# A change to a kernel

A Trainium2 kernel in raw Bass. Each change is traced through the code before it is run; then its result is given, and at the end why.

## The inputs

The reference program's inputs, by name, type and shape:

~~~text
x: float32 [64, 128, 128]
adj: float32 [64, 128, 128]
nodemask: bool [64, 128]
L0_gnn_W1: float32 [128, 128]
L0_gnn_b1: float32 [128]
L0_gnn_W2: float32 [128, 128]
L0_gnn_b2: float32 [128]
L0_gnn_eps: float32 [1]
L1_gnn_W: float32 [128, 256]
L1_gnn_b: float32 [128]
L2_gnn_weight: float32 [128, 128]
L2_gnn_bias: float32 [128]
L3_gnn_W1: float32 [256, 128]
L3_gnn_b1: float32 [128]
L3_gnn_W2: float32 [128, 128]
L3_gnn_b2: float32 [128]
L3_gnn_gamma: float32 [128]
L3_gnn_beta: float32 [128]
~~~

## The kernel

This version passes the check below. Parts that the changes do not touch are left out, as marked.

~~~python
import concourse.bass as bass
from concourse import mybir
from contextlib import ExitStack
from functools import partial
P = 128
B = 64
GROUP = 2
GROUPS = B // GROUP
SLOTS = 4
ROUNDS = GROUPS // SLOTS
PERIOD = 24.2
APART = PERIOD / SLOTS
AGES1 = 4
# ... lines 14 to 16 left out
ELL = 4
CSR = 2
SLOT_W = ELL * P
CSR_W = CSR * P
CAPACITY = CSR_W
CH = 384
TILES = CH // P
ALL_CHUNKS = -(-P * P // CH)
# ... lines 25 to 34 stand in the diff
    ALU = mybir.AluOpType
    ACT = mybir.ActivationFunctionType
    AX = mybir.AxisListType
    hh_s = nc.dram_tensor("hh_scratch", (GROUPS, P, GROUP * 2 * P), f32).ap()
    res_s = nc.dram_tensor("res_scratch", (GROUPS, P, GW), f32).ap()
    ot_s = nc.dram_tensor("ot_scratch", (GROUPS, P, GW), bf16).ap()
    ctx = ExitStack()
    with ctx:
        def sb(name, shape, dt=f32):
            return ctx.enter_context(nc.sbuf_tensor(name, shape, dt))
        def sem(name):
            return ctx.enter_context(nc.semaphore(name))
        front = sb("front", [P, FRONT_W])
        back = sb("back", [P, BACK_W])
        C = {n: front[:, i * P:(i + 1) * P] for i, n in enumerate(FRONT)}
# ... lines 50 to 55 stand in the diff
        minus = sb("minus", [P, GROUP])
        l2w = sb("l2w", [P, P])
        l2b = sb("l2b", [P, P])
        tri = sb("tri", [P, P], bf16)
        diff = sb("diff", [P, P], bf16)
        ones_b = sb("ones_b", [P, P], bf16)
        zeros = sb("zeros", [P, P])
        tq = sb("tq", [P, P], bf16)
        edge_i = sb("edge_i", [P, CH], i32)
        edge = sb("edge", [P, CH])
        edge1 = sb("edge1", [P, CH])
        edge7 = sb("edge7", [P, CSR_W])
        ident3 = sb("ident3", [P, ELL - 1, P], f32r)
        odd = sb("odd", [P, ELL - 1, P], bf16)
        place = sb("place", [P, ELL])
        listed_i = sb("listed_i", [P, CSR], i32)
        listed = sb("listed", [P, CSR])
        scaled_id = sb("scaled_id", [P, P])
        eps_col = sb("eps_col", [P, 1])
        mask8 = sb("mask8", [P, B], u8)
        mask = sb("mask", [P, B])
        diag = sb("diag", [P, B])
        seeds = sb("seeds", [P, 12])
        w2mean = sb("w2mean", [P, 1])
        w2c = sb("w2c", [P, P])
# ... lines 81 to 87 stand in the diff
        K4, K2 = range(SLOTS), range(2)
        def slots(name, width=P, dt=f32):
            return [sb(f"{name}{k}", [P, GROUP, width], dt) for k in K4]
        X, AT = slots("X"), slots("AT")
        A = slots("A")
# ... lines 93 to 98 left out
        t = [slots(f"t{l}_") for l in range(3)]
        xn = [slots(f"x{l + 1}_") for l in range(3)]
# ... lines 101 to 118 left out
        flaw = sb("flaw", [P, B + GROUPS], bf16)
# ... lines 120 to 135 left out
        S = [sb(f"S{q}", [P, GROUP, CSR_W], f32r) for q in K2]
        T = [sb(f"T{q}", [P, GROUP, CSR_W], f32r) for q in K2]
# ... lines 138 to 196 left out
        aS_ps = bank[4][:, 0:CH]
        aY_ps = bank[5][:, 0:CH].rearrange("p (t f) -> p t f", t=TILES)
        aO_ps = bank[7][:, 0:P]
        aoff_ps = bank[6][:, 0:B]
        def first_tiles(buf):
            return buf[:, 0:CH].rearrange("p (t f) -> p t f", t=TILES)
        def run(ap):
            return ap.rearrange("p a f -> p (a f)")
        aS, aT, abegun = run(S[0][:, :, :])[:, 0:CH], run(T[0][:, :, :])[:, 0:CH], run(begun[0][:, :, :])[:, 0:CH]
        aHu, aHl, apos = gHu[0][:, 0, :], gHl[0][:, 0, :], Qp[0][:, 0, :]
        aST, asq = ST[0][:, 0:TILES, :], sqE[0][:, 0:TILES, :]
        aWS, ayn, ahT = ym[0][:, 0, 0:TILES, :], yC[0][:, 0:TILES, :], hE[0][:, 0:CH]
        assum, aesd, aerstd = ssum[0][:, 0:TILES], esd[0][:, 0:TILES], erstd[0][:, 0:TILES]
# ... lines 210 to 215 stand in the diff
        s_diag = sem("diag_loaded")
        s_setp = sem("pool_setup_done")
        s_diff = sem("diagonal_of_diff")
        s_ident = sem("identities_placed")
        s_v = sem("vector_setup_steps")
        s_scaled = sem("scaled_identity_ready")
        s_bias = sem("biases_split")
        s_tables = sem("edge_tables_ready")
        s_center = sem("layer2_centered")
        x_loaded = [sem(f"x_loaded{k}") for k in K4]
        a_loaded = [sem(f"a_loaded{k}") for k in K4]
        at_loaded = [sem(f"at_loaded{k}") for k in K4]
# ... lines 228 to 235 left out
        s = {n: sem(n) for n in names}
        stored = [sem(f"group_stored{k}") for k in K4]
        ot_stored = [sem(f"ot_stored{k}") for k in K4]
        cnt_ready = sem("cnt_ready")
        count_psum = sem("count_psum")
        most_done = sem("most_done")
        off_ready = sem("off_ready")
        most_ready = sem("most_ready")
        got_loaded = [sem(f"got_loaded{q}") for q in K2]
        gh_loaded = [sem(f"gh_loaded{q}") for q in K2]
        gres_loaded = [sem(f"gres_loaded{q}") for q in K2]
# ... lines 247 to 251 left out
        b = {n: sem("u_" + n) for n in names3}
        out_stored = [sem(f"out_stored{q}") for q in K2]
# ... lines 254 to 259 left out
        a["stored"] = sem("graph_stored")
        def after(engine, name, n):
            engine.wait_ge(a[name], UNITS + n)
        SLOT_STORED = ROUNDS * 2 * 16 + 1
        def staggered(stages, r, counts, ages):
            times = [(at + APART * k, i, k) for i, (at, _) in enumerate(stages) for k in K4]
            for at, i, k in sorted((at % PERIOD, i, k) for at, i, k in times):
                age = int((stages[i][0] + APART * k) // PERIOD)
                assert age < AGES1
                if age in ages:
                    stages[i][1](k, r - age, counts[age][k])
        def count(r):
# ... lines 272 to 284 stand in the diff
                    for n in counts[age]:
                        engine.wait_ge(x_loaded[0], n)
                staggered(stages, r, counts, range(AGES1))
        def wait_past(engine, semaphore, n):
            if not isinstance(n, int) or n > 0:
                engine.wait_ge(semaphore, n)
        T3 = {"idx": 0, "T": 2.44, "spu": 3.82, "hs": 6.51, "beg": 7.08, "Qp": 7.27, "rows": 8.02, "spl": 8.21, "kS": 11.23, "V": 11.89,
              "g0": 12.34, "T2": 14.04, "r0": 14.78, "cols": 15.16, "gc": 15.34, "kST": 15.55, "g1": 15.81, "rc": 16.63, "r1": 17.9,
# ... lines 293 to 305 left out
        def passage(dense, edges, once=()):
            plan = [(at, 0, i, 0, stage) for i, (at, stage) in enumerate(once)]
# ... lines 308 to 312 left out
            for i, (at, stage) in enumerate(edges):
                for q in K2:
                    for p in range(AGES):
                        if p + int((at + PERIOD3 / 2 * q) // PERIOD3) < AGES:
                            u = 2 * p + q
                            then = PERIOD3 / 2 * u + at
# ... lines 319 to 321 left out
        def units(engine, stages, counted=()):
# ... lines 323 to 325 left out
            with engine.Fori(AGES, last) as p:
                counts = {d: engine.snap(2 * p + 1 + d) for d in range(-2 * AGES, 2)}
                for d in counted:
                    engine.wait_ge(s["a0_ready"], counts[d])
                flow(stages, p, counts.get, range(AGES))
            for late in range(AGES):
                flow(stages, last + late, constant(last + late), range(late, AGES))
        def every_graph(engine, body):
            with engine.Fori(0, GROUPS) as p:
                for h in K2:
                    body(p, h, p * 2 + h)
# ... lines 337 to 348 stand in the diff
                    load(X[k][:, :, :], x_d, SLOTS * (r + 1) + k, x_loaded[k])
            def next_at(k, r, n):
                if not is_last(r):
                    sp.wait_ge(s["sums_psum"], n)
                    sp.wait_ge(s["ai_done"], n)
                    sp.wait_ge(s["ot_ready"], n)
                    sp.wait_ge(s["unlike_done"], n)
                    load(AT[k][:, :, :], at_d, SLOTS * (r + 1) + k, at_loaded[k])
            def next_a(k, r, n):
                if not is_last(r):
                    sp.wait_ge(s["xT_psum"], n)
                    load(A[k][:, :, :], a_d, SLOTS * (r + 1) + k, a_loaded[k])
            def keep(buf, dst, ready, kept):
                def stage(k, r, n):
                    sp.wait_ge(s_const, 16)
                    sp.wait_ge(s[ready], n)
                    sp.dma_start(dst[bass.ds(SLOTS * r + k, 1), :, :].rearrange("o p c -> p (o c)"),
                                 run(buf[k][:, :, :])).then_inc(kept[k], 16)
                return stage
            def load_ot(u, q):
                sp.dma_start(run(gOT[q][:, :, :]), ot_s[bass.ds(u, 1), :, :].rearrange("o p c -> p (o c)")).then_inc(got_loaded[q], 16)
            def load_h(u, q):
                sp.dma_start(run(gH[q][:, :, :]), hh_s[bass.ds(u, 1), :, :].rearrange("o p c -> p (o c)")).then_inc(gh_loaded[q], 16)
            def load_res(u, q):
                sp.dma_start(run(gRES[q][:, :, :]), res_s[bass.ds(u, 1), :, :].rearrange("o p c -> p (o c)")).then_inc(gres_loaded[q], 16)
            def first_units():
                for q in K2:
                    sp.wait_ge(ot_stored[q], 17)
                    load_ot(q, q)
                for q in K2:
                    sp.wait_ge(stored[q], 33)
# ... lines 380 to 394 left out
            def store(q, u, count):
                sp.wait_ge(b["out_ready"], count())
                sp.dma_start(out_d[bass.ds(u * GROUP, GROUP), :, :].rearrange("g p f -> p g f"), y4[q][:, :, :]).then_inc(out_stored[q], 16)
            dense_stages = [(24.2, next_a), (25.28, next_x), (25.66, next_at), (26.27, keep(ot, ot_s, "ot_ready", ot_stored)),
# ... lines 399 to 403 left out
            for k in K4:
                sp.wait_ge(stored[k], SLOT_STORED)
                sp.wait_ge(ot_stored[k], ROUNDS * 16 + 1)
            sp.wait_ge(most_ready, 1)
            fullest = sp.value_load(most_i[0:1, 0:1], min_val=0, max_val=P * P)
            with sp.If(fullest > CAPACITY):
                for q in K2:
                    sp.wait_ge(out_stored[q], UNITS // 2 * 16 + 1)
                def load_adj(g):
                    sp.dma_start(aA[:, :], a_g[bass.ds(g, 1), :, :].rearrange("o p c -> p (o c)")).then_inc(a["A_loaded"], 16)
# ... lines 414 to 417 left out
                after(sp, "counted", B)
                def graph(p, h, g):
                    load_adj(g)
                    sp.dma_start(gH[0][:, h, :], hh_s[bass.ds(p, 1), :, h * 2 * P:(h + 1) * 2 * P].rearrange("o p c -> p (o c)")).then_inc(a["in_loaded"], 16)
                    sp.dma_start(aAT[:, :], at_g[bass.ds(g, 1), :, :].rearrange("o p c -> p (o c)")).then_inc(a["in_loaded"], 16)
                    sp.dma_start(gRES[0][:, h, :], res_s[bass.ds(p, 1), :, h * P:(h + 1) * P].rearrange("o p c -> p (o c)")).then_inc(a["res_loaded"], 16)
                    after(sp, "out_ready", g + 1)
                    sp.dma_start(out_d[bass.ds(g, 1), :, :].rearrange("o p c -> p (o c)"), ay4).then_inc(a["stored"], 16)
                every_graph(sp, graph)
                sp.wait_ge(a["stored"], 16 * B + 1)
            for q in K2:
# ... lines 429 to 469 stand in the diff
                nc.gpsimd.tensor_tensor(A0[k][:, :, :], A[k][:, :, :], spread_rows(scaled_id[:, :]), ALU.add).then_inc(s["a0_ready"], 1)
            def add_identity(k, r, n):
                pool.wait_ge(at_loaded[k], 16 * r + 16)
                wait_past(pool, s["gT_psum"], n - SLOTS)
                nc.gpsimd.tensor_tensor(AD[k][:, :, :], AT[k][:, :, :], spread_rows(ident[:, :]), ALU.add).then_inc(s["ai_done"], 1)
            def scale_adj(k, r, n):
                pool.wait_ge(s["ai_done"], n)
                pool.wait_ge(s["dis_ready"], n)
                nc.gpsimd.tensor_tensor(AD[k][:, :, :], AD[k][:, :, :], spread_cols(dis[:, k, :]), ALU.mult).then_inc(s["ad_ready"], 1)
            def mark_edges(k, r, n):
                pool.wait_ge(at_loaded[k], 16 * r + 16)
                pool.wait_ge(ot_stored[k], 16 * r + 1)
                nc.gpsimd.tensor_tensor(ot[k][:, :, :], AT[k][:, :, :], spread_rows(ident[:, :]), ALU.subtract).then_inc(s["ot_ready"], 1)
            def find_holes(k, r, n):
                pool.wait_ge(s_setp, 3)
                pool.wait_ge(s["sums_ready"], n)
                nc.gpsimd.tensor_scalar(hole[:, k, :], deg[:, k, :], -1.0, None, ALU.is_equal).then_inc(s["hole_found"], 1)
            def keep_counts(k, r, n):
                pool.wait_ge(s["hole_found"], n)
                nc.gpsimd.tensor_tensor(found[:, bass.ds(SLOTS * r + k, 1), :].rearrange("p o c -> p (o c)"), deg[:, k, :], hole[:, k, :], ALU.add).then_inc(s["found_ready"], 1)
            def guard_root(k, r, n):
                pool.wait_ge(s["dis0_done"], n)
                wait_past(pool, s["t2_done"], n - SLOTS)
                nc.gpsimd.tensor_tensor(dis[:, k, :], dis0[:, k, :], hole[:, k, :], ALU.subtract).then_inc(s["dis_ready"], 1)
            def negate_mean(k, r, n):
                pool.wait_ge(s["var1"], n)
                wait_past(pool, s["shift1"], n - SLOTS)
                nc.gpsimd.tensor_tensor(mean1[k][:, :], mv[1][k][:, :, 0], minus[:, :], ALU.mult).then_inc(s["mean1"], 1)
            def make_shift(k, r, n):
                pool.wait_ge(s["mean1"], n)
                pool.wait_ge(s["rstd1"], n)
                wait_past(pool, s["x2_ready"], n - SLOTS)
                nc.gpsimd.tensor_tensor(shift1[k][:, :], mean1[k][:, :], rstd[1][k][:, :], ALU.mult).then_inc(s["shift1"], 1)
            def add_bias2(k, r, n):
# ... lines 504 to 506 left out
                wait_past(pool, s["t2_done"], n - SLOTS)
                nc.gpsimd.tensor_tensor(xb[k][:, :, :], xn[1][k][:, :, :], spread_rows(l2b[:, :]), ALU.add).then_inc(s["xb_ready"], 1)
# ... lines 509 to 520 left out
            def add_ends(q, u, count):
                pool.wait_ge(gh_loaded[q], (u - q) * 8 + 16)
                wait_past(pool, b["HE1_psum"], count(2))
                nc.gpsimd.tensor_tensor(hs[q][:, :, :], gH[q][:, :, 0:P], gH[q][:, :, P:2 * P], ALU.add).then_inc(b["hs_ready"], 1)
            def add_halves(q, u, count):
                pool.wait_ge(b["ymE0_ready"], count())
                pool.wait_ge(b["ymE1_ready"], count())
                nc.gpsimd.tensor_tensor(half[:, :, :, :], ym[q][:, :, 0:2, :], ym[q][:, :, 2:4, :], ALU.add).then_inc(b["half_done"], 1)
            def add_pairs(q, u, count):
                pool.wait_ge(b["half_done"], count())
                wait_past(pool, b["tot_ready"], count(2))
                nc.gpsimd.tensor_tensor(accE[q][:, :, :], half[:, :, 0, :], half[:, :, 1, :], ALU.add).then_inc(b["accE_ready"], 1)
            def times_gamma(q, u, count):
                pool.wait_ge(b["tot_ready"], count())
                nc.gpsimd.tensor_tensor(tot[q][:, :, :], tot[q][:, :, :], spread_rows(C["gamma"]), ALU.mult).then_inc(b["gout_done"], 1)
            def add_residual(q, u, count):
# ... lines 537 to 539 left out
                nc.gpsimd.tensor_tensor(tout[q][:, :, :], tot[q][:, :, :], gRES[q][:, :, :], ALU.add).then_inc(b["tout_ready"], 1)
            def weights(q, u, count):
# ... lines 542 to 547 left out
                nc.gpsimd.tensor_tensor(wE[q][:, :], erstd[q][:, :], fits[:, bass.ds(u, 1), :].rearrange("p o d -> p (o d)"), ALU.mult).then_inc(b["wE_ready"], 1)
            def out_mean(q, u, count):
                pool.wait_ge(b["omv_ready"], count())
                wait_past(pool, b["oshift_ready"], count(2))
                nc.gpsimd.tensor_tensor(omean[q][:, :], omv[q][:, :, 0], minus[:, :], ALU.mult).then_inc(b["omean_ready"], 1)
            def out_shift(q, u, count):
                pool.wait_ge(b["omean_ready"], count())
                pool.wait_ge(b["orstd_done"], count())
                wait_past(pool, b["out_ready"], count(2))
                nc.gpsimd.tensor_tensor(oshift[q][:, :], omean[q][:, :], orstd[q][:, :], ALU.mult).then_inc(b["oshift_ready"], 1)
            dense_stages = [(3.9, add_scaled), (20.34, add_identity), (20.37, mark_edges), (26.78, find_holes), (28.51, keep_counts), (33.57, negate_mean),
# ... lines 559 to 565 stand in the diff
            fullest = pool.value_load(most_i[0:1, 0:1], min_val=0, max_val=P * P)
            with pool.If(fullest > CAPACITY):
                def graph(p, h, g):
                    after(pool, "in_loaded", 32 * g + 32)
                    nc.gpsimd.tensor_tensor(halves(aHu), halves(gH[0][:, h, :]), spread_rows(zeros[:, :]), ALU.add).then_inc(a["split_up"], 1)
                    after(pool, "split_up", g + 1)
                    nc.gpsimd.tensor_tensor(aHl, gH[0][:, h, :], aHu.bitcast(f32), ALU.subtract).then_inc(a["split_done"], 1)
                    nc.gpsimd.tensor_tensor(aATs[:, 0, :], aAT[:, :], zeros[:, :], ALU.add).then_inc(a["at_high"], 1)
# ... lines 574 to 576 left out
                    nc.gpsimd.tensor_tensor(aATs[:, 1, :], rest[:, :], zeros[:, :], ALU.add).then_inc(a["at_middle"], 1)
                    after(pool, "at_middle", g + 1)
                    nc.gpsimd.tensor_tensor(aATs[:, 2, :], rest[:, :], aATs[:, 1, :], ALU.subtract).then_inc(a["at_split"], 1)
                    after(pool, "O_ready", g + 1)
                    nc.gpsimd.tensor_tensor(agout, aosb, C["gamma"], ALU.mult).then_inc(a["gamma_done"], 1)
                    after(pool, "gamma_done", g + 1)
                    after(pool, "res_loaded", 16 * g + 16)
                    nc.gpsimd.tensor_tensor(atout, agout, gRES[0][:, h, :], ALU.add).then_inc(a["t_done"], 1)
# ... lines 585 to 594 stand in the diff
            act.wait_ge(s_setp, 2)
            def ln_std(layer):
                def stage(k, r, n):
                    act.wait_ge(s[f"var{layer}"], n)
                    nc.scalar.activation(std[layer][k][:, :], mv[layer][k][:, :, 1], ACT.Sqrt, bias=eps_col[:, 0:1]).then_inc(s[f"std{layer}"], 1)
                return stage
            def evict(src, dst, wait, done, func=ACT.Copy, **kw):
                def stage(k, r, n):
                    act.wait_ge(s[wait], n)
                    nc.scalar.activation(dst[k][:, :, :], src, func, **kw).then_inc(s[done], 1)
                return stage
            def root_rowsum(k, r, n):
                act.wait_ge(s["found_ready"], n)
                wait_past(act, s["dis0_done"], n - SLOTS)
                nc.scalar.activation(rsq[:, k, :], found[:, bass.ds(SLOTS * r + k, 1), :].rearrange("p o c -> p (o c)"), ACT.Sqrt, bias=ones_f[:, 0:1]).then_inc(s["rsq_ready"], 1)
            def keep_sums(k, r, n):
                wait_past(act, s["res_ready"], n - SLOTS)
                wait_past(act, s["found_ready"], n - SLOTS)
                wait_past(act, s["rdeg_ready"], n - SLOTS)
# ... lines 614 to 626 left out
            def keep_hh(k, r, n):
                act.wait_ge(stored[k], 32 * r + 1)
                act.wait_ge(s["hh_psum"], n)
                nc.scalar.activation(hh[k][:, :, :], hh_ps, ACT.Copy).then_inc(s["hh_ready"], 1)
            def store_ot(k, r, n):
                act.wait_ge(s["ot_ready"], n)
                act.dma_start(ot_s[bass.ds(SLOTS * r + k, 1), :, :].rearrange("o p c -> p (o c)"), run(ot[k][:, :, :])).then_inc(ot_stored[k], 16)
            def identities():
# ... lines 635 to 662 left out
            def hidden_ell(g):
                def stage(q, u, count):
                    act.wait_ge(b[f"HE{g}_psum"], count())
                    wait_past(act, b[f"YE{g}_psum"], count(1))
                    nc.scalar.activation(hE[g][:, :], HE_ps, ACT.Relu, bias=C["L3_b1"]).then_inc(b[f"hE{g}_ready"], 1)
                return stage
            def hidden_csr(q, u, count):
                act.wait_ge(b["HC_psum"], count())
                wait_past(act, b["YC_psum"], count(1))
                nc.scalar.activation(hC[:, :], run(HC_ps), ACT.Relu, bias=C["L3_b1"]).then_inc(b["hC_ready"], 1)
            def square_ell(g):
                def stage(q, u, count):
# ... lines 675 to 682 left out
            def spread(q, u, count):
# ... lines 684 to 687 left out
                nc.scalar.activation(esd[q][:, :], ssum[q][:, :], ACT.Sqrt, bias=eps_col[:, 0:1], scale=invp).then_inc(b["esd_ready"], 1)
            def out_std(q, u, count):
                act.wait_ge(b["omv_ready"], count())
                wait_past(act, b["orstd_done"], count(2))
                nc.scalar.activation(ostd[q][:, :], omv[q][:, :, 1], ACT.Sqrt, bias=eps_col[:, 0:1]).then_inc(b["ostd_ready"], 1)
            def apply_out(q, u, count):
                act.wait_ge(b["oshift_ready"], count())
                act.wait_ge(out_stored[q], (u - q) * 8 + 1)
                for g in K2:
                    last = nc.scalar.activation(y4[q][:, g, :], tout[q][:, g, :], ACT.Identity, bias=oshift[q][:, g:g + 1],
                                                scale=orstd[q][:, g:g + 1])
                last.then_inc(b["out_ready"], 1)
            dense_stages = [(6.13, keep_hT), (9.59, relu_u), (18.14, ln_std(0)), (22.88, keep_xT), (25.51, keep_sums), (26.81, keep_p), (29.16, root_rowsum),
                     (32.43, ln_std(1)), (34.71, apply1), (37.63, keep_gT), (44.5, ln_std(2)), (46.32, apply2), (51.26, keep_x3T),
                     (54.46, keep_hh)]
# ... lines 703 to 709 stand in the diff
            fullest = act.value_load(most_i[0:1, 0:1], min_val=0, max_val=P * P)
            with act.If(fullest > CAPACITY):
                def graph(p, h, g):
                    with act.Fori(0, ALL_CHUNKS) as c:
                        n = g * ALL_CHUNKS + c + 1
# ... lines 715 to 719 left out
                        nc.scalar.activation(ahT, aH_ps, ACT.Relu, bias=C["L3_b1"]).then_inc(a["hT_ready"], 1)
# ... lines 721 to 723 left out
                        nc.scalar.activation(aesd, assum, ACT.Sqrt, bias=eps_col[:, 0:1], scale=invp).then_inc(a["sd_ready"], 1)
# ... lines 725 to 729 left out
                    nc.scalar.activation(ostd[0][:, 0:1], omv[0][:, 0, 1:2], ACT.Sqrt, bias=eps_col[:, 0:1]).then_inc(a["ostd_ready"], 1)
                every_graph(act, graph)
        @block.vector
        def _(dve):
            step = [0]
            def then(ins):
# ... lines 736 to 765 stand in the diff
                nc.vector.tensor_scalar(b2mean[:, :], b2mean[:, :], invp, None, ALU.mult)
                then(nc.vector.tensor_scalar(w2mean[:, :], w2mean[:, :], invp, None, ALU.mult))
                nc.vector.tensor_scalar(row_out, row, b2mean[:, 0:1], None, ALU.subtract)
                then(nc.vector.tensor_scalar(matrix_out, matrix, w2mean[:, 0:1], None, ALU.subtract))
            def center_layer2():
                center(C["L2_b"], C["L2_W"], l2b[:, :], l2w[:, :])
                nc.vector.memset(seeds[:, 11:12], 0.0).then_inc(s_center, 1)
# ... lines 773 to 785 stand in the diff
                    for g in range(GROUP):
                        last = nc.vector.bn_stats(stats[layer][k][:, g, :], t[layer][k][:, g, :])
                    last.then_inc(s[f"stats{layer}"], 1)
                def ln_var(k, r, n):
                    dve.wait_ge(s_const, 16)
# ... lines 791 to 804 left out
            def find_flaws(k, r, n):
                dve.wait_ge(at_loaded[k], 16 * r + 16)
                wait_past(dve, s["unlike_done"], n - 2)
                nc.vector.scalar_tensor_tensor(run(unlike[k % 2][:, :, :]), flat(AT[k]), 1.0, flat(AT[k]), ALU.is_equal, ALU.not_equal,
                                               accum_out=flawed[:, bass.ds(SLOTS * r + k, 1)]).then_inc(s["unlike_done"], 1)
            def sum0(k, r, n):
                dve.wait_ge(x_loaded[k], 16 * r + 16)
# ... lines 812 to 816 left out
            def degrees(k, r, n):
                dve.wait_ge(s["sums_ready"], n)
                wait_past(dve, s["z_done"], n - SLOTS)
# ... lines 820 to 843 left out
            stats1, var1, rstd1, _ = layer_norm(1)
            stats2, var2, rstd2, _ = layer_norm(2)
# ... lines 846 to 886 left out
            def sums_ell(g):
                def stage(q, u, count):
# ... lines 889 to 900 left out
            def weigh_ell(g):
                def stage(q, u, count):
                    dve.wait_ge(b["wE_ready"], count())
                    wait_past(dve, b["half_done"], count(2))
                    nc.vector.tensor_tensor(ym[q][:, g, :, :], YE_ps[g], spread_last(wE[q][:, g * ELL:(g + 1) * ELL]), ALU.mult).then_inc(b[f"ymE{g}_ready"], 1)
                return stage
            def weigh_csr(q, u, count):
                dve.wait_ge(b["wE_ready"], count())
                wait_past(dve, b["O_psum"], count(2))
                nc.vector.tensor_tensor(yC[q][:, :, :], YC_ps, spread_last(wE[q][:, 2 * ELL:ROWS3]), ALU.mult).then_inc(b["yC_ready"], 1)
            def total(q, u, count):
# ... lines 912 to 914 left out
                nc.vector.tensor_tensor(tot[q][:, :, :], O_ps, accE[q][:, :, :], ALU.add).then_inc(b["tot_ready"], 1)
# ... lines 916 to 920 left out
            def out_var(q, u, count):
                dve.wait_ge(s_const, 16)
# ... lines 923 to 931 left out
                nc.vector.reciprocal(orstd[q][:, :], ostd[q][:, :]).then_inc(b["orstd_done"], 1)
            dense_stages = [(5.48, find_flaws), (14.94, sum0), (15.62, stats0), (16.57, var0), (19.4, rstd0), (20.43, apply0), (26.49, degrees), (27.21, sum1a),
                     (28.48, sum1b), (30.57, stats1), (31.6, inverse_root), (31.93, var1), (32.89, rstd1), (39.51, sum2),
                     (41.27, stats2), (42.85, var2), (44.78, rstd2)]
# ... lines 936 to 942 stand in the diff
            fullest = dve.value_load(most_i[0:1, 0:1], min_val=0, max_val=P * P)
            with dve.If(fullest > CAPACITY):
                nc.vector.tensor_scalar(edge1[:, :], edge[:, :], 1.0, None, ALU.add)
                def mark(n):
                    after(dve, "A_loaded", 16 * n)
                    nc.vector.tensor_scalar(nz[:, :], aA[:, :], 0.0, None, ALU.not_equal).then_inc(a["nz_done"], 1)
                    after(dve, "nz_done", n)
                with dve.Fori(0, B) as g:
                    mark(g + 1)
                    nc.vector.tensor_reduce(cntf[:, bass.ds(g, 1)], nz[:, :], AX.X, ALU.add).then_inc(a["counted"], 1)
                after(dve, "counted", B)
# ... lines 954 to 957 left out
                def graph(p, h, g):
# ... lines 959 to 961 left out
                    nc.vector.tensor_tensor_scan(rank[:, :], nz[:, :], zeros[:, :], 0.0, ALU.add, ALU.add).then_inc(a["rank_done"], 1)
                    after(dve, "rank_done", g + 1)
                    nc.vector.scalar_tensor_tensor(pos32[:, :], rank[:, :], goff[:, 0:1], nz[:, :], ALU.add, ALU.mult).then_inc(a["shifted"], 1)
                    with dve.Fori(0, ALL_CHUNKS) as c:
# ... lines 966 to 968 left out
                        nc.vector.tensor_scalar(abegun, edge[:, :], goff[:, 0:1], None, ALU.is_ge).then_inc(a["begun_ready"], 1)
# ... lines 970 to 975 left out
                        nc.vector.tensor_tensor(aWS, aM_ps, aST, ALU.mult).then_inc(a["WS_ready"], 1)
                        after(dve, "sq_ready", n)
                        nc.vector.tensor_reduce(assum, asq, AX.X, ALU.add).then_inc(a["ssum_ready"], 1)
# ... lines 979 to 982 left out
                        nc.vector.tensor_scalar(goff[:, :], goff[:, :], float(CH), None, ALU.subtract).then_inc(a["shifted"], 1)
                        after(dve, "O_psum", n)
                        nc.vector.tensor_tensor(acc[:, :], acc[:, :], aO_ps, ALU.add).then_inc(a["acc_done"], 1)
# ... lines 986 to 989 left out
                    dve.wait_ge(s_const, 16)
# ... lines 991 to 993 left out
                    nc.vector.reciprocal(orstd[0][:, 0:1], ostd[0][:, 0:1]).then_inc(a["orstd_done"], 1)
                    after(dve, "orstd_done", g + 1)
                    dve.wait_ge(a["stored"], 16 * g + 1)
                    nc.vector.tensor_scalar(ay4, atout, omv[0][:, 0, 0:1], orstd[0][:, 0:1], ALU.subtract, ALU.mult).then_inc(a["out_ready"], 1)
# ... lines 998 to 1005 stand in the diff
                for g in range(GROUP):
                    last = nc.tensor.matmul(out[:, g, :], lhs(g), rhs(g), start=bias is None,
                                            stop=bias is None or g == GROUP - 1)
                last.then_inc(s[done], 1)
            l3_w = back[:, P * BACK.index("L3_W1a"):P * (BACK.index("L3_W1a") + 2)]
            def hidden0(k, r, n):
                pe.wait_ge(s["a0_ready"], n)
                pe.wait_ge(x_loaded[k], 16 * r + 16)
# ... lines 1014 to 1019 stand in the diff
                wait_past(pe, s["sums_ready"], n - 1)
                pe.wait_ge(at_loaded[k], 16 * r + 16)
                for g in range(GROUP):
                    last = nc.tensor.matmul(sums_ps[:, g, :], AT[k][:, g, :], beta1[:, :], start=True, stop=True)
                last.then_inc(s["sums_psum"], 1)
            def mlp0b(k, r, n):
                if isinstance(r, int) and r == 0:
# ... lines 1027 to 1029 left out
                products(y_ps, lambda g: rT[k][:, g, :], lambda g: C["L0_W2"], "y_psum", bias=bias0)
# ... lines 1031 to 1037 left out
            def project1(k, r, n):
                if isinstance(r, int) and r == 0:
                    pe.wait_ge(s_const, 16)
# ... lines 1041 to 1100 left out
            def gather_ell(g):
                def stage(q, u, count):
# ... lines 1103 to 1135 left out
            def mlp_ell(g):
                def stage(q, u, count):
# ... lines 1138 to 1161 left out
            dense_stages = [(5.87, hidden0), (7.19, mlp0a), (12.19, mlp0b), (21.57, count_row), (22.18, turn1), (24.73, project1), (36.61, aggregate2),
# ... lines 1163 to 1210 left out
def kernel(x, adj, nodemask, L0_gnn_W1, L0_gnn_b1, L0_gnn_W2, L0_gnn_b2, L0_gnn_eps, L1_gnn_W, L1_gnn_b,
           L2_gnn_weight, L2_gnn_bias, L3_gnn_W1, L3_gnn_b1, L3_gnn_W2, L3_gnn_b2, L3_gnn_gamma, L3_gnn_beta):
    import numpy as np
    import concourse.bacc as bacc
    from concourse.bass_utils import run_bass_kernel_spmd
    x, adj = np.asarray(x), np.asarray(adj)
    def grouped(a):
        return np.ascontiguousarray(a.reshape(GROUPS, GROUP, P, P).transpose(0, 2, 1, 3).reshape(GROUPS, P, GW))
    adj_t = np.ascontiguousarray(adj.transpose(0, 2, 1))
    w1 = np.asarray(L1_gnn_W)
    w3 = np.asarray(L3_gnn_W1)
    def rows(*vectors):
# ... lines 1223 to 1243 stand in the diff
~~~

## The check

Each version is built for the chip and then run in the instruction-level simulator with its race detector on. The run must end, and the outputs must be finite and agree with the reference within bounds. A version can fail by a data race, a semaphore race, a deadlock, NaN or inf, wrong values, a read of memory that it has not written, or a refusal by the build. The simulator fills memory that was never written with NaN and refuses most reads of bytes that still belong to an earlier tile.

## Change 1, to the kernel above

~~~diff
--- before.py
+++ after.py
@@ -25,10 +25,10 @@
 LN_EPS = 1e-5
 FRONT = ["L0_W1", "L0_W2", "L0_b2"]
 BACK = ["L1_WaT", "L1_WbT", "L2_W", "L3_W1a", "L3_W1b", "L3_W2", "L1_b", "L2_b", "L3_b2", "gamma", "beta"]
-COLS = ["L0_b1", "L0_eps", "L3_b1"]
+COLS = ["L0_b1", "L3_b1"]
 FRONT_W = len(FRONT) * P + len(COLS)
 BACK_W = len(BACK) * P
-def gnn_stack(nc, x_d, a_d, at_d, mask_d, diag_d, front_d, back_d, a_g, at_g, out_d):
+def gnn_stack(nc, x_d, a_d, at_d, mask_d, diag_d, front_d, back_d, eps_d, a_g, at_g, out_d):
     f32, bf16, f16 = mybir.dt.float32, mybir.dt.bfloat16, mybir.dt.float16
     i32, u8 = mybir.dt.int32, mybir.dt.uint8
     f32r = mybir.dt.float32r
@@ -50,6 +50,7 @@
         C.update({n: back[:, i * P:(i + 1) * P] for i, n in enumerate(BACK)})
         for i, n in enumerate(COLS):
             C[n] = front[:, len(FRONT) * P + i:len(FRONT) * P + i + 1]
+        eps0 = sb("eps0", [P, 1])
         ident = sb("ident", [P, P])
         ones_f = sb("ones_f", [P, 1])
         beta1 = sb("beta1", [P, P + 1])
@@ -81,7 +82,7 @@
         b2mean = sb("b2mean", [P, 1])
         b2c = sb("b2c", [P, P])
         split = [sb(f"split{n}", [P, P]) for n in range(4)]
-        part = [sb(f"part{n}", [P, P], bf16) for n in range(9)]
+        part = [sb(f"part{n}", [P, P], bf16) for n in range(6)]
         bias0 = sb("bias0", [P, GROUP, P], bf16)
         bias1 = sb("bias1", [P, GROUP, P], bf16)
         bias3 = sb("bias3", [P, ELL, P], bf16)
@@ -210,6 +211,8 @@
         aosb, agout, atout, ay4 = accE[0][:, 0, :], tot[0][:, 0, :], tout[0][:, 0, :], y4[0][:, 0, :]
         aA, aAT, rest, nz = (hC[:, i * P:(i + 1) * P] for i in range(4))
         rank, pos32, acc, goff = sqC[:, 0, :], sqC[:, 1, :], sqC[:, 2, :], orstd[1][:, 0:1]
+        s_eps = sem("epsilon_loaded")
+        s_fill = sem("vector_fills_done")
         s_front = sem("first_constants_loaded")
         s_const = sem("const_loaded")
         s_mask = sem("mask_loaded")
@@ -272,13 +275,16 @@
             return [SLOTS * r + k + 1 for k in K4]
         def is_last(r):
             return isinstance(r, int) and r == ROUNDS - 1
-        def rounds(engine, stages, between={}, counted=()):
+        def rounds(engine, stages, once=(), counted=()):
             def all_counts(r):
                 return [count(r - age) for age in range(AGES1)]
-            for r in range(AGES1):
-                staggered(stages, r, all_counts(r), range(r + 1))
-                if r in between:
-                    between[r]()
+            plan = [(at, 0, i, 0, stage) for i, (at, stage) in enumerate(once)]
+            for i, (at, stage) in enumerate(stages):
+                for k in K4:
+                    for r in range(AGES1 - int((at + APART * k) // PERIOD)):
+                        plan.append((PERIOD * r + at + APART * k, 1, i, k, partial(stage, k, r, SLOTS * r + k + 1)))
+            for _, _, _, _, call in sorted(plan, key=lambda x: x[:4]):
+                call()
             with engine.Fori(AGES1, ROUNDS - 1) as r:
                 counts = [[engine.snap(n) for n in ns] for ns in all_counts(r)]
                 for age in counted:
@@ -337,12 +343,16 @@
         block = ctx.enter_context(nc.Block())
         @block.sync
         def _(sp):
-            sp.dma_start(front[:, :], front_d).then_inc(s_front, 16)
             def load(dst, src, group, sm):
                 sp.dma_start(dst.rearrange("p g f -> p (g f)"), src[bass.ds(group, 1), :, :].rearrange("o p c -> p (o c)")).then_inc(sm, 16)
-            for k in K4:
-                load(A[k][:, :, :], a_d, k, a_loaded[k])
-                load(X[k][:, :, :], x_d, k, x_loaded[k])
+            load(A[0][:, :, :], a_d, 0, a_loaded[0])
+            sp.dma_start(front[:, :], front_d).then_inc(s_front, 16)
+            load(A[1][:, :, :], a_d, 1, a_loaded[1])
+            sp.dma_start(back[:, :], back_d).then_inc(s_const, 16)
+            load(AT[0][:, :, :], at_d, 0, at_loaded[0])
+            load(A[2][:, :, :], a_d, 2, a_loaded[2])
+            load(A[3][:, :, :], a_d, 3, a_loaded[3])
+            load(AT[3][:, :, :], at_d, 3, at_loaded[3])
             def next_x(k, r, n):
                 if not is_last(r):
                     sp.wait_ge(s["t0_done"], n)
@@ -429,41 +439,30 @@
                 sp.wait_ge(out_stored[q], UNITS // 2 * 16 + 1)
         @block.gpsimd
         def _(pool):
-            nc.gpsimd.memset(zeros[:, :], 0.0)
-            nc.gpsimd.memset(ident[:, :], 0.0)
-            nc.gpsimd.memset(ones_b[:, :], 1.0)
+            nc.gpsimd.memset(eps_col[:, :], LN_EPS)
+            nc.gpsimd.memset(ones_f[:, :], 1.0)
+            nc.gpsimd.memset(minus[:, :], -1.0)
             nc.gpsimd.memset(tri[:, :], 1.0)
-            nc.gpsimd.memset(eps_col[:, :], LN_EPS)
-            nc.gpsimd.memset(bias0[:, :, :], 0.0)
-            nc.gpsimd.memset(bias1[:, :, :], 0.0)
-            nc.gpsimd.memset(bias3[:, :, :], 0.0)
-            nc.gpsimd.memset(ones_f[:, :], 1.0)
-            nc.gpsimd.memset(beta1[:, P:P + 1], 1.0)
-            nc.gpsimd.memset(minus[:, :], -1.0)
-            for i in range(ELL - 1):
-                nc.gpsimd.memset(odd[:, i, :], 2.0 * i + 1.0)
-            for i in range(ELL):
-                nc.gpsimd.memset(place[:, i:i + 1], float(i))
-            nc.gpsimd.memset(diff[:, :], 0.0).then_inc(s_setp, 1)
+            nc.gpsimd.memset(diff[:, :], 0.0)
+            nc.gpsimd.memset(ident[:, :], 0.0).then_inc(s_setp, 1)
             pool.wait_ge(s_setp, 1)
             nc.gpsimd.affine_select(out=ident[:, :], in_=ident[:, :], compare_op=ALU.not_equal, fill=1.0,
                                     base=0, pattern=[[-1, P]], channel_multiplier=1).then_inc(s_setp, 1)
+            nc.gpsimd.iota(edge_i[:, :], pattern=[[1, CH]], base=0, channel_multiplier=0)
+            nc.gpsimd.iota(listed_i[:, :], pattern=[[P, CSR]], base=0, channel_multiplier=1)
+            nc.gpsimd.affine_select(out=tri[:, :], in_=tri[:, :], compare_op=ALU.is_ge, fill=0.0,
+                                    base=-1, pattern=[[1, P]], channel_multiplier=-1)
+            nc.gpsimd.affine_select(out=diff[:, :], in_=diff[:, :], compare_op=ALU.not_equal, fill=1.0,
+                                    base=0, pattern=[[-1, P]], channel_multiplier=1).then_inc(s_diff, 1)
+            pool.wait_ge(s_diff, 1)
+            nc.gpsimd.affine_select(out=diff[:, :], in_=diff[:, :], compare_op=ALU.not_equal, fill=-1.0,
+                                    base=-1, pattern=[[-1, P]], channel_multiplier=1).then_inc(s_setp, 1)
             def spread_rows(row):
                 return row.unsqueeze(1).to_broadcast([P, GROUP, P])
             def spread_cols(ap):
                 return ap.unsqueeze(2).to_broadcast([P, GROUP, P])
             def halves(ap):
                 return ap.rearrange("p (a f) -> p a f", f=P)
-            def index_constants():
-                nc.gpsimd.iota(edge_i[:, :], pattern=[[1, CH]], base=0, channel_multiplier=0)
-                nc.gpsimd.iota(listed_i[:, :], pattern=[[P, CSR]], base=0, channel_multiplier=1)
-                nc.gpsimd.affine_select(out=tri[:, :], in_=tri[:, :], compare_op=ALU.is_ge, fill=0.0,
-                                        base=-1, pattern=[[1, P]], channel_multiplier=-1)
-                nc.gpsimd.affine_select(out=diff[:, :], in_=diff[:, :], compare_op=ALU.not_equal, fill=1.0,
-                                        base=0, pattern=[[-1, P]], channel_multiplier=1).then_inc(s_diff, 1)
-                pool.wait_ge(s_diff, 1)
-                nc.gpsimd.affine_select(out=diff[:, :], in_=diff[:, :], compare_op=ALU.not_equal, fill=-1.0,
-                                        base=-1, pattern=[[-1, P]], channel_multiplier=1).then_inc(s_setp, 1)
             pool.wait_ge(s_scaled, 1)
             def add_scaled(k, r, n):
                 pool.wait_ge(a_loaded[k], 16 * r + 16)
@@ -559,7 +558,7 @@
                      (34.21, make_shift), (34.26, guard_root), (35.9, scale_adj), (37.09, add_bias2), (48.2, residual)]
             edge_stages = [(T3["spl"], split_lower), (T3["hs"], add_ends), (T3["a1"], add_halves), (T3["a2"], add_pairs), (T3["gm"], times_gamma),
                       (T3["rs"], add_residual), (T3["w"], weights), (T3["om"], out_mean), (T3["sh"], out_shift)]
-            rounds(pool, dense_stages, between={0: index_constants}, counted=(1,))
+            rounds(pool, dense_stages, counted=(1,))
             passage(dense_stages, edge_stages)
             units(pool, edge_stages, counted=(0, 1))
             pool.wait_ge(most_ready, 1)
@@ -585,10 +584,16 @@
                 every_graph(pool, graph)
         @block.scalar
         def _(act):
-            act.dma_start(back[:, :], back_d).then_inc(s_const, 16)
+            def load(dst, src, group, sm):
+                act.dma_start(run(dst[:, :, :]), src[group:group + 1, :, :].rearrange("o p c -> p (o c)")).then_inc(sm, 16)
+            act.dma_start(eps0[:, :], eps_d).then_inc(s_eps, 16)
+            load(X[0], x_d, 0, x_loaded[0])
+            load(X[1], x_d, 1, x_loaded[1])
             act.dma_start(mask8[:, :], mask_d).then_inc(s_mask, 16)
-            for k in K4:
-                act.dma_start(run(AT[k][:, :, :]), at_d[k:k + 1, :, :].rearrange("o p c -> p (o c)")).then_inc(at_loaded[k], 16)
+            load(AT[1], at_d, 1, at_loaded[1])
+            load(X[2], x_d, 2, x_loaded[2])
+            load(AT[2], at_d, 2, at_loaded[2])
+            load(X[3], x_d, 3, x_loaded[3])
             act.dma_start(diag[:, :], diag_d).then_inc(s_diag, 16)
             nc.scalar.preload_act_table(ACT.Sqrt)
             act.wait_ge(s_front, 16)
@@ -703,7 +708,7 @@
             edge_stages = [(T3["spu"], split_upper), (T3["Qp"], keep_Q), (T3["kS"], keep_S), (T3["kST"], keep_ST), (T3["r0"], hidden_ell(0)),
                       (T3["r1"], hidden_ell(1)), (T3["rc"], hidden_csr), (T3["s0"], square_ell(0)), (T3["s1"], square_ell(1)),
                       (T3["sqc"], square_csr), (T3["std"], spread), (T3["fstd"], out_std), (T3["app"], apply_out)]
-            rounds(act, dense_stages, between={0: identities})
+            rounds(act, dense_stages, once=[(PERIOD, identities)])
             passage(dense_stages, edge_stages)
             units(act, edge_stages)
             act.wait_ge(most_ready, 1)
@@ -736,30 +741,44 @@
                 ins.then_inc(s_v, 1)
                 step[0] += 1
                 dve.wait_ge(s_v, step[0])
+            nc.vector.memset(bias0[:, :, :], 0.0)
+            nc.vector.memset(ones_b[:, :], 1.0)
+            nc.vector.memset(bias1[:, :, :], 0.0)
+            nc.vector.memset(bias3[:, :, :], 0.0)
+            nc.vector.memset(zeros[:, :], 0.0)
+            nc.vector.memset(beta1[:, P:P + 1], 1.0)
+            for i in range(ELL - 1):
+                nc.vector.memset(odd[:, i, :], 2.0 * i + 1.0)
+            for i in range(ELL):
+                nc.vector.memset(place[:, i:i + 1], float(i))
+            for i, counter in enumerate(stored + ot_stored + out_stored + [a["stored"]]):
+                nc.vector.memset(seeds[:, i:i + 1], 0.0).then_inc(counter, 1)
+            nc.vector.memset(flaw[:, :], 0.0).then_inc(s_fill, 1)
+            dve.wait_ge(s_fill, 1)
             dve.wait_ge(s_setp, 2)
-            dve.wait_ge(s_front, 16)
-            then(nc.vector.tensor_scalar(w2mean[:, :], C["L0_eps"], 1.0, None, ALU.add))
+            dve.wait_ge(s_eps, 16)
+            then(nc.vector.tensor_scalar(w2mean[:, :], eps0[:, :], 1.0, None, ALU.add))
             nc.vector.tensor_scalar(scaled_id[:, :], ident[:, :], w2mean[:, 0:1], None, ALU.mult).then_inc(s_scaled, 1)
             def split_bias(row, bias, copies, m):
+                def keep(r, ap):
+                    return nc.vector.tensor_copy(bias[32 * r:32 * r + 1, :, :], ap[32 * r:32 * r + 1, :].unsqueeze(1).to_broadcast([1, copies, P]))
+                keep(0, row)
                 then(nc.vector.tensor_copy(part[m][:, :], row))
                 then(nc.vector.tensor_tensor(split[0][:, :], row, part[m][:, :], ALU.subtract))
+                keep(1, split[0])
                 then(nc.vector.tensor_copy(part[m + 1][:, :], split[0][:, :]))
                 then(nc.vector.tensor_tensor(split[1][:, :], split[0][:, :], part[m + 1][:, :], ALU.subtract))
-                then(nc.vector.tensor_copy(part[m + 2][:, :], split[1][:, :]))
-                for r in range(3):
-                    last = nc.vector.tensor_copy(bias[32 * r:32 * r + 1, :, :], part[m + r][32 * r:32 * r + 1, :].unsqueeze(1).to_broadcast([1, copies, P]))
+                last = keep(2, split[1])
                 last.then_inc(s_bias, 1)
-            split_bias(C["L0_b2"], bias0, GROUP, 0)
-            for i, counter in enumerate(stored + ot_stored + out_stored + [a["stored"]]):
-                nc.vector.memset(seeds[:, i:i + 1], 0.0).then_inc(counter, 1)
             def edge_tables():
                 dve.wait_ge(s_setp, 3)
-                dve.wait_ge(s_diag, 16)
                 nc.vector.tensor_copy(listed[:, :], listed_i[:, :])
                 then(nc.vector.tensor_copy(edge[:, :], edge_i[:, :]))
                 nc.vector.tensor_scalar(edge7[:, :], edge[:, 0:CSR_W], 2.0, 2.0 * ELL - 1.0, ALU.mult, ALU.add)
-                nc.vector.scalar_tensor_tensor(tq[:, :], tri[:, :], 2.0, ident[:, :], ALU.mult, ALU.add)
-                nc.vector.tensor_scalar(flaw[:, 0:B], diag[:, :], 1.0, None, ALU.not_equal).then_inc(s_tables, 1)
+                nc.vector.scalar_tensor_tensor(tq[:, :], tri[:, :], 2.0, ident[:, :], ALU.mult, ALU.add).then_inc(s_tables, 1)
+            def diagonal_flaws():
+                dve.wait_ge(s_diag, 16)
+                nc.vector.tensor_scalar(flaw[:, 0:B], diag[:, :], 1.0, None, ALU.not_equal)
             def center(row, matrix, row_out, matrix_out):
                 nc.vector.tensor_reduce(b2mean[:, :], row, AX.X, ALU.add)
                 then(nc.vector.tensor_reduce(w2mean[:, :], matrix, AX.X, ALU.add))
@@ -773,13 +792,16 @@
             def center_layer3():
                 center(C["L3_b2"], C["L3_W2"], b2c[:, :], w2c[:, :])
             def split_layer3():
-                split_bias(b2c[:, :], bias3, ELL, 3)
+                split_bias(b2c[:, :], bias3, ELL, 4)
+            def split_layer1():
+                split_bias(C["L1_b"], bias1, GROUP, 2)
+            edge_tables()
+            dve.wait_ge(s_front, 16)
+            split_bias(C["L0_b2"], bias0, GROUP, 0)
+            dve.wait_ge(s_mask, 16)
+            then(nc.vector.tensor_copy(mask[:, :], mask8[:, :]))
             dve.wait_ge(s_const, 16)
-            dve.wait_ge(s_mask, 16)
-            nc.vector.tensor_copy(mask[:, :], mask8[:, :])
             nc.vector.tensor_copy(beta1[:, 0:P], C["beta"])
-            split_bias(C["L1_b"], bias1, GROUP, 6)
-            center_layer2()
             def layer_norm(layer):
                 def ln_stats(k, r, n):
                     dve.wait_ge(s[f"t{layer}_done"], n)
@@ -936,7 +958,7 @@
             edge_stages = [(T3["beg"], begin), (T3["T"], slot_edges), (T3["T2"], list_edges), (T3["d0"], sums_ell(0)), (T3["d1"], sums_ell(1)), (T3["dc"], sums_csr),
                       (T3["rec"], invert), (T3["x0"], weigh_ell(0)), (T3["x1"], weigh_ell(1)), (T3["yn"], weigh_csr),
                       (T3["tot"], total), (T3["st"], out_stats), (T3["ag"], out_var), (T3["frec"], out_rstd)]
-            rounds(dve, dense_stages, between={1: center_layer3, 2: split_layer3, 3: edge_tables}, counted=(1, 2, 3))
+            rounds(dve, dense_stages, once=[(21, split_layer1), (22, center_layer2), (26, center_layer3), (26.1, diagonal_flaws), (72, split_layer3)], counted=(1, 2, 3))
             passage(dense_stages, edge_stages, once=[(COUNTED, cast_counts), (COUNTED + 1.2, fullest_graph)])
             units(dve, edge_stages, counted=range(-8, 1))
             dve.wait_ge(most_ready, 1)
@@ -998,8 +1020,8 @@
                 every_graph(dve, graph)
         @block.tensor
         def _(pe):
-            pe.wait_ge(s_front, 16)
             pe.wait_ge(s_setp, 2)
+            pe.wait_ge(s_fill, 1)
             def products(out, lhs, rhs, done, bias=None):
                 if bias is not None:
                     nc.tensor.matmul(out, ones_b[:, :], bias[:, :, :], start=True, stop=False)
@@ -1014,6 +1036,8 @@
                 wait_past(pe, s["rT_ready"], n - 1)
                 products(hT_ps, lambda g: X[k][:, g, :], lambda g: A0[k][:, g, :], "hT_psum")
             def mlp0a(k, r, n):
+                if isinstance(r, int) and r == 0:
+                    pe.wait_ge(s_front, 16)
                 pe.wait_ge(s["hT_ready"], n)
                 nc.tensor.matmul(u_flat, C["L0_W1"], flat(hT0[k]), start=True, stop=True).then_inc(s["u_psum"], 1)
             def count_row(k, r, n):
@@ -1223,21 +1247,21 @@
         return [np.broadcast_to(np.asarray(v).reshape(1, P), (P, P)) for v in vectors]
     def side_by_side(parts):
         return np.ascontiguousarray(np.concatenate([np.asarray(m) for m in parts], axis=1))
-    cols = [np.asarray(L0_gnn_b1).reshape(P, 1), np.broadcast_to(np.asarray(L0_gnn_eps).reshape(1, 1), (P, 1)),
-            np.asarray(L3_gnn_b1).reshape(P, 1)]
+    cols = [np.asarray(L0_gnn_b1).reshape(P, 1), np.asarray(L3_gnn_b1).reshape(P, 1)]
     first = side_by_side([L0_gnn_W1, L0_gnn_W2] + rows(L0_gnn_b2) + cols)
     consts = side_by_side([w1[:, :P].T, w1[:, P:].T, L2_gnn_weight, w3[:P], w3[P:], L3_gnn_W2]
                           + rows(L1_gnn_b, L2_gnn_bias, L3_gnn_b2, L3_gnn_gamma, L3_gnn_beta))
     arrays = {
         "x_groups": grouped(x), "adj_groups": grouped(adj), "adjT_groups": grouped(adj_t),
         "diagonal": np.ascontiguousarray(np.diagonal(adj, axis1=1, axis2=2).T),
-        "nodemask_T": np.ascontiguousarray(np.asarray(nodemask).T).view(np.uint8), "first_constants": first, "constants": consts,
+        "nodemask_T": np.ascontiguousarray(np.asarray(nodemask).T).view(np.uint8), "first_constants": first, "epsilon": np.ascontiguousarray(np.broadcast_to(np.asarray(L0_gnn_eps).reshape(1, 1), (P, 1))),
+        "constants": consts,
         "adj": np.ascontiguousarray(adj), "adj_T": adj_t,
     }
     nc = bacc.Bacc("TRN2", target_bir_lowering=False, num_devices=1)
     ap = {n: nc.dram_tensor(n, a.shape, mybir.dt.from_np(a.dtype), kind="ExternalInput").ap() for n, a in arrays.items()}
     out = nc.dram_tensor("out", (B, P, P), mybir.dt.float32, kind="ExternalOutput").ap()
-    gnn_stack(nc, ap["x_groups"], ap["adj_groups"], ap["adjT_groups"], ap["nodemask_T"], ap["diagonal"], ap["first_constants"], ap["constants"],
+    gnn_stack(nc, ap["x_groups"], ap["adj_groups"], ap["adjT_groups"], ap["nodemask_T"], ap["diagonal"], ap["first_constants"], ap["constants"], ap["epsilon"],
               ap["adj"], ap["adj_T"], out)
     r = run_bass_kernel_spmd(nc, [arrays], core_ids=[0])
     return r.results[0]["out"]
~~~

### Trace

1. The hunks in order.
 - COLS drops "L0_eps", so FRONT_W = 3·128+2. `eps_d` is added, with an `eps0` tile [128,1].
 - `part` shrinks from 9 to 6.
 - New semaphores `s_eps` and `s_fill`.
 - `rounds` sorts its prologue by absolute time and takes `once` in place of `between`.
 - SP and ACT share out the first loads differently. `back` moves to SP.
 - Pool keeps six memsets and does its iota and affine_select work at the start.
 - ACT: `identities` becomes a once-stage at 24.2.
 - DVE takes the other memsets, the seeds and a `flaw` memset. `split_bias` is rewritten, `edge_tables` moves earlier, `diagonal_flaws` is split off, and the layer-1 and layer-2 preparation moves into the rounds.
 - PE moves its `s_front` wait into `mlp0a` and adds an `s_fill` wait.
 - Host: `cols` has two entries and an "epsilon" array is added.

2. Do columns and arguments match? COLS gives L0_b1 at column 384 and L3_b1 at 385. The host concatenates W1, W2, b2 and then two columns: 386 in all. The call passes `ap["constants"], ap["epsilon"], ap["adj"]`, and the signature reads `back_d, eps_d, a_g`. `eps0` is [128,1], as is the array. They match.

3. Does the prologue keep order and coverage? Old round r ran a stage of age `int((at+APART*k)//PERIOD)` on data round r−age, sorted by time modulo PERIOD. The absolute time PERIOD·(r−age)+at+APART·k equals PERIOD·r + remainder, so the order is the same. New r runs over `range(AGES1 - age)`. For age 0 that is 0..3; for age 2 (ACT `keep_hh` at 54.46, k=0) it is 0..1, and the old rounds 2 and 3 gave r = 0, 1. The count `SLOTS * r + k + 1` equals `count(r)[k]`. The steady loop from AGES1 is unaltered. Once-stages are called without arguments, and each is defined without any.

4. Is each first load issued exactly once? SP issues A0, A1, A2, A3, AT0, AT3, front and back. ACT issues eps0, X0, X1, mask, AT1, X2, AT2, X3 and diag. Every slot has one load of 16. `x_loaded[k]` now gets its first 16 from ACT and the rest from SP. SP's next one follows `sp.wait_ge(s["t0_done"], n)`, and `sum0`, placed before t0 is done, waits `x_loaded[k]` at 16. Two DMAs never share the semaphore in flight there. For AT, `next_at` waits `sums_psum`, `ai_done`, `ot_ready` and `unlike_done`, whose printed producers wait `at_loaded[k]`.

5. Pool setup: do s_setp values still mean what readers need? ident's memset is the last of six and raises it to 1; affine_select of ident gives 2; the second diff select gives 3. eps_col, ones_f and minus precede value 1. The Trainium skill's GPSIMD page warns that consecutive Pool instructions are no barrier across cores; here every select works in place on its own partitions and follows the wait for 1, and the second diff select follows `pool.wait_ge(s_diff, 1)`. edge_i, listed_i and tri are issued before the step that gives 3, and each core runs its shares in order.

6. Memsets moved to DVE used to be covered by s_setp = 2. Who reads them now?
 - PE reads ones_b, beta1 column 128 and bias0: `pe.wait_ge(s_fill, 1)` stands at its top.
 - Pool reads zeros. It waits `s_scaled`, which DVE raises only after `dve.wait_ge(s_fill, 1)`.
 - ACT waits only s_setp 2 and s_front; could `identities` read odd or place too early? Its body is left out. It stands at 24.2, after `keep_hT` at 6.13, which works from PE's hT product, and PE issues nothing before s_fill. That chain orders it if keep_hT waits hT_psum, as its place implies.
 - DVE's own readers follow its s_fill wait.

7. beta1[:, 0:P] is copied by DVE after s_const, and `count_row` prints no wait on that copy. Is it ordered? The copy precedes all DVE dense stages. On PE, mlp0b of k=1 (12.19+6.05 = 18.24) reuses y_ps ahead of count_row k=0 at 21.57. That needs DVE's k=0 reading of y_ps to be done, but those waits lie in lines 1027 to 1029. The change leaves both the copy's place before the stages and PE's order as they were, so this path is not altered.

8. PE without s_front at the top: hidden0 reads X and A0; A0 comes from A and scaled_id, now fed by eps0 after `dve.wait_ge(s_eps, 16)`. The first front use is `C["L0_W1"]` in mlp0a with its new wait at r == 0; mlp0b comes later on PE. DVE waits s_front before reading L0_b2; ACT still waits it.

9. split_bias. Row 0 is the bf16 of row; row 32 the bf16 of split[0], after `then`; row 64 the bf16 of split[1], after `then`. These are the values that part[m..m+2] held. Parts 0–1, 2–3 and 4–5 fit six. Reuse of split[0]: keep(1) is followed on DVE by two `then` waits on later instructions. keep(2)'s read of split[1] is followed by several more before the next write. The bias memsets finish before the row writes, by s_fill. The s_bias order stays layer 0, layer 1, layer 3.

10. Is bias1 ready for its user? split_layer1 stands at 21 on DVE, after apply0 of k=0 at 20.43, so the x1 chain to PE no longer implies it. PE must wait s_bias at 2. project1 opens with `pe.wait_ge(s_const, 16)` and its next lines are left out; s_bias was already a counting semaphore with an increment per layer. The printed lines show no missing wait, but this is the thinnest spot.

11. center_layer2 at 22: l2b is read by add_bias2 on xn[1], which needs var1 from DVE at 31.93, later on the same in-order queue. center_layer3 at 26 precedes split_layer3 at 72. w2mean's reuse follows many `then` waits after scaled_id's read.

12. s_tables is now raised before the diagonal part of flaw. Does a flaw reader depend on it? The diagonal write at 26.1 comes before cast_counts in the passage on the same engine, and any count signal raised there covers it. The flaw memset was waited through s_fill.

13. Could setup deadlock? DVE waits s_setp 2, s_eps, s_setp 3, s_front, s_mask and s_const. Pool reaches 3 before waiting s_scaled, and the DMAs are issued without waits. No cycle. Seeds 0..10 and 11 fit twelve columns; the increments of 0..10 now come earlier, and users still wait for the odd 1.

14. Resources: SBUF falls by 3·256 bytes and rises by 4. Two semaphores are added; the total cannot be formed from the printed lines.

15. No printed line yields a fault. The riskiest new access is PE's read of bias1 after its move, closed only by a counted s_bias wait that is not printed; the moved memsets are closed by `pe.wait_ge(s_fill, 1)`. The forecast is a pass.

Verdict before the run: it passes the check (chance of passing: 85 in 100).

### Result

The version passed the check. It also gave the right result on a Trainium2 chip.

## Why change 1 passed

A near version failed with a data race:

~~~text
RaceCondition: Single-core race (core 0)
READ(mask) without proper synchronization with prior op WRITE(mask) which is DVE instruction #39, but this READ is only synchronized with DVE instructions through #38.
Prior Instruction I-3871 : DVE TensorCopy wait:S[mask_loaded]>=16 out=[dt.float32@mask_set:[[64, 128], [1, 64]]] in=[dt.uint8@mask8_set:[[64, 128], [1, 64]]] 
[cut]
~~~

From that version to this one:

~~~diff
--- before.py
+++ after.py
@@ -800,5 +800,5 @@
             split_bias(C["L0_b2"], bias0, GROUP, 0)
             dve.wait_ge(s_mask, 16)
-            nc.vector.tensor_copy(mask[:, :], mask8[:, :])
+            then(nc.vector.tensor_copy(mask[:, :], mask8[:, :]))
             dve.wait_ge(s_const, 16)
             nc.vector.tensor_copy(beta1[:, 0:P], C["beta"])
~~~

The place most easily broken is the mask copy. In the earlier passing kernel `nc.vector.tensor_copy(mask[:, :], mask8[:, :])` was bare, but `split_bias(C["L1_b"], bias1, GROUP, 6)` followed it, and the `then` calls there made DVE wait on increments of later DVE instructions. Change 1 moves that work to once-stages at 21 and 22, so nothing after the copy and before the rounds makes DVE wait on it.

This version closes it with `then(nc.vector.tensor_copy(mask[:, :], mask8[:, :]))`: the copy raises `s_v` and DVE waits for that value before going on.

The near version lacked the wrapper. Its message says the read of mask is ordered only with DVE instructions through #38, and the write is #39. Counted from one in the printed code: 25 memsets, two for the scaled identity, four in `edge_tables`, seven in `split_bias`. So #38 is `keep(2, split[1])`, which raises `s_bias`, and the mask copy is #39. The reader is cut from the message; likely its order came through that `s_bias` increment.

The rule comes from the message: a read must be ordered after its write's completion. The Trainium skill's page on the Vector engine agrees: a same-engine read after write is not safe by queue order alone, and a semaphore between the two makes it safe.

The trace in hindsight. The forecast was right, but no step examined the mask copy, the place where the near version failed; the forecast rested on the other checks, and step 15 names those of steps 6 and 10.

The `split_bias` and `center_layer2` waits that followed the beta1 copy now run at 21 and 22; the path that step 7 names is not altered. Step 14's "falls by 3·256 bytes and rises by 4" omits one column: FRONT_W goes from 387 to 386, 4 bytes less per partition, so the net is minus 768. Step 1 lists the seeds among what DVE takes over, but DVE set them before as well. Steps 10 and 15 put the weakest spot at bias1; the near version failed at the mask copy.

Steps 6 (`identities`), 7, 10 and 12 rested on left-out lines. The result settles that bias1, beta1 and flaw are ordered for their readers in the simulator; which unprinted waits do it stays unknown.

To carry over. When a setup block with completion waits is moved later, list every bare write that stood just before it on that engine, and find what now orders each write before its first reader.
